# A change to a kernel

A Trainium2 kernel in raw Bass. Each change is traced through the code before it is run; then its result is given, and at the end why.

## The inputs

From the reference program:

~~~python
kernel_name = 'mk_adaln_d1_jaxref_r8_f7d8bc'
~~~

The reference program's inputs, by name, type and shape:

~~~text
L0_attn_x: float32 [16, 512, 128]
L0_attn_Win: float32 [128, 256]
L0_attn_bin_: float32 [256]
L0_attn_Bp: float32 [256, 16]
L0_attn_Cp: float32 [16, 256]
L0_attn_Dp: float32 [256]
L0_attn_Wout: float32 [256, 128]
L0_attn_bout: float32 [128]
L0_ffn_Wr: float32 [128, 8]
L0_ffn_br: float32 [8]
L0_ffn_W1: float32 [8, 128, 512]
L0_ffn_b1: float32 [8, 512]
L0_ffn_g1: float32 [8, 512]
L0_ffn_be1: float32 [8, 512]
L0_ffn_W2: float32 [8, 512, 128]
L0_ffn_b2: float32 [8, 128]
L0_ffn_g2: float32 [8, 128]
L0_ffn_be2: float32 [8, 128]
L0_c: float32 [16, 128]
L0_wmod: float32 [128, 768]
~~~

## The kernel

This version passes the check below. Parts that the changes do not touch are left out, as marked.

~~~python
from contextlib import ExitStack
import concourse.bass as bass
from concourse import mybir
def adaln_ssm_moe_kernel(nc, x_in, win_in, bin_in, bp_in, cp_in, dp_in, wout_in, bout_in, wr_in, br_in,
                         w1_in, b1_in, g1_in, be1_in, w2_in, b2_in, g2_in, be2_in, c_in, wmod_in, out):
    F32, F32R, BF16 = mybir.dt.float32, mybir.dt.float32r, mybir.dt.bfloat16
    I32, U32 = mybir.dt.int32, mybir.dt.uint32
    ALU = mybir.AluOpType
    ACT = mybir.ActivationFunctionType
    AX = mybir.AxisListType.X
    B, L, D = x_in.shape
    P = 128
    J = L // P
    T = B * L
    NT = T // P
    DI, NS = bp_in.shape
    CI = DI // P
    E, _, F = w1_in.shape
    CF = F // P
    TOPK = 2
    EPS = 1e-5
    DECAY = 0.9
    REGION = T + P
    EXPERT_TILES = TOPK * NT + E
    SPARE = E * REGION
    NSPARE = EXPERT_TILES - TOPK * NT
    ROW = D + 2
    NOWHERE = 65536.0
    assert D == P and EXPERT_TILES % 8 == 0 and B % 2 == 0
    x_v = x_in.rearrange("b l d -> (b l) d").rearrange("(n p) d -> p n d", p=P)
    out_v = out.rearrange("b l d -> (b l) d").rearrange("(n p) d -> p n d", p=P)
    rows_d = nc.dram_tensor("expert_rows", (SPARE + NSPARE * P, ROW), F32, kind="Internal").ap()
    results_d = nc.dram_tensor("expert_results", (TOPK * T, D), F32, kind="Internal").ap()
    results_v = results_d.rearrange("(n p k) d -> p n (k d)", p=P, k=TOPK)
    gates_d = nc.dram_tensor("gate_b_rows", (1, B * D), F32, kind="Internal").ap()
    with ExitStack() as ctx:
        def sb(name, shape, dt=F32):
            return ctx.enter_context(nc.sbuf_tensor(name, shape, dt))
        def sem(name):
            return ctx.enter_context(nc.semaphore(name))
        bank = [ctx.enter_context(nc.psum_tensor(f"bank{n}", [P, 512], F32)) for n in range(8)]
        X = sb("X", [P, NT, D])
        W1hi = sb("W1hi", [P, E, F], F32R)
        W1lo = sb("W1lo", [P, E, F], F32R)
        W2 = sb("W2", [P, E * CF, D])
        c2 = sb("c2", [P, E, D])
        g2 = sb("g2", [P, E, D])
        be2 = sb("be2", [P, E, D])
# ... lines 49 to 72 left out
        gb_abs = sb("gb_abs", [B, D])
        g1r = sb("g1r", [E * CF, P])
        be1r = sb("be1r", [E * CF, P])
        g1T = sb("g1T", [P, E * CF])
        g1m = sb("g1m", [P, E * CF])
        be1T = sb("be1T", [P, E * CF])
        spread = [sb(f"spread_{q}", [P, CF, P]) for q in range(2)]
        b1f = sb("b1f", [E, F])
        b1hi = sb("b1hi", [E, F], F32R)
        b1lo = sb("b1lo", [E, F], F32R)
        b1_parts = sb("b1_parts", [2, E, F], F32R)
        onesr = sb("onesr", [2, P], F32R)
        onesf = sb("onesf", [2, P])
        offs = sb("offs", [P, P], I32)
        ident = sb("ident", [P, P])
        before = sb("before", [P, P], BF16)
        ones = sb("ones", [P, P], BF16)
        decay = sb("decay", [P, L])
        eps = sb("eps", [P, 1])
        iota_e = sb("iota_e", [P, E])
        iota_ei = sb("iota_ei", [P, E], I32)
        base_e = sb("base_e", [P, E])
        token_i = sb("token_i", [P, NT], I32)
        token = sb("token", [P, NT])
        padding = sb("padding", [P, ROW])
        lead = sb("lead", [P, NT])
        n1 = [sb(f"n1_{q}", [P, J, D]) for q in range(2)]
        h1T = [sb(f"h1T_{q}", [P, L]) for q in range(2)]
        xi = [sb(f"xi_{q}", [P, CI, L]) for q in range(2)]
# ... lines 102 to 135 left out
        W1E = 2
        w1_raw = [t[:].rearrange("p e i -> p (e i)")[:, 0:W1E * F].rearrange("p (e f) -> p e f", e=W1E)
                  for t in (past, hop)]
        tile_e = sb("tile_e", [P, EXPERT_TILES])
        tile_hop = sb("tile_hop", [P, EXPERT_TILES])
        pe_experts = sb("pe_experts", [P, 4 + EXPERT_TILES], I32)
        dve_experts = sb("dve_experts", [P, 4 + EXPERT_TILES], I32)
        pool_experts = sb("pool_experts", [P, EXPERT_TILES], I32)
        tile_row = sb("tile_row", [P, EXPERT_TILES], I32)
        SLOTS = 4
        hrow = [rows[0][:, n, :] for n in range(SLOTS)]
        h3hi = [sb(f"h3hi_{q}", [P, P], F32R) for q in range(2)]
        h3lo = [sb(f"h3lo_{q}", [P, P], F32R) for q in range(2)]
        r = h1T
        rT = h2T
        stf = [sb(f"stf_{q}", [P, 6]) for q in range(2)]
# ... lines 152 to 162 left out
        gate = sb("gate", [P, TOPK, NT])
# ... lines 164 to 168 left out
        XL = B // 2
        x_loaded = [sem(f"x_loaded{n}") for n in range(XL)]
# ... lines 171 to 173 left out
        w2_loaded, gains_loaded, rows_loaded = (
            sem("w2_loaded"), sem("gains_loaded"), sem("rows_loaded"))
        b2_loaded = sem("b2_loaded")
# ... lines 177 to 185 left out
        (x1_ready, n2_ready, t2_done, h2T_ready, back_done, logit_done, rows_ready, logit_ready, best_ready,
         besti_ready, hot_ready, hots_ready, carry_ready, rank_done, place_ready, placed_ready, slot_ready,
         hotsum_ready, ids_ready) = [sem(n) for n in (
             "x1_ready", "n2_ready", "t2_done", "h2T_ready", "back_done", "logit_done", "rows_ready", "logit_ready",
             "best_ready", "besti_ready", "hot_ready", "hots_ready", "carry_ready", "rank_done", "place_ready",
             "placed_ready", "slot_ready", "hotsum_ready", "ids_ready")]
        mv_ready, ve_ready, guess_ready, nm_ready = [sem(n) for n in ("mv_ready", "ve_ready", "guess_ready", "nm_ready")]
        newton = [[sem(f"{what}{n}_ready") for what in ("sq", "hv", "rs")] for n in range(3)]
        stats_ready, first_stats_ready = sem("stats_ready"), sem("first_stats_ready")
        spread_ready = sem("spread_ready")
        bias_done, means_done, c2_ready, w2_ready = sem("bias_done"), sem("means_done"), sem("c2_ready"), sem("w2_ready")
        rows_stored = [sem(f"rows_stored{q}") for q in range(2)]
        count_done, table_step, table_ready, padding_stored = (
            sem("count_done"), sem("table_step"), sem("table_ready"), sem("padding_stored"))
        hrow_loaded = [sem(f"hrow_loaded{n}") for n in range(SLOTS)]
        (t3_done, h3hi_ready, h3lo_ready, h_done, r_ready, tr_done, rT_ready, y_done, stf_ready, v0_ready, v_ready, sty_ready,
         vg_ready, vs_ready, y_ready, targets_ready, target_ready) = [sem(n) for n in (
             "t3_done", "h3hi_ready", "h3lo_ready", "h_done", "r_ready", "tr_done", "rT_ready", "y_done", "stf_ready", "v0_ready",
             "v_ready", "sty_ready", "vg_ready", "vs_ready", "y_ready", "targets_ready", "target_ready")]
        mve_ready, sde_ready, rse_ready = sem("mve_ready"), sem("sde_ready"), sem("rse_ready")
        results_stored = [sem(f"results_stored{q}") for q in range(2)]
        gate_ready = sem("gate_ready")
# ... lines 208 to 212 left out
        PER = 16 * J * TOPK
        def on(i, n):
            return not isinstance(i, int) or 0 <= i < n
        FIRST1, LOOP1, LAST1 = -2, (6, B - 2), B + 2
        TURN = 8
        FIRST2, LOOP2, LAST2 = -1, (8, (EXPERT_TILES - 2) // TURN * TURN), EXPERT_TILES + 5
        assert B % 2 == 0 and E == B // 2
        def norms(s):
            return slice(0 if on(s - 1, EXPERT_TILES) else 1, 2 if on(s - 4, EXPERT_TILES) else 1)
        def run(engine, step, first, loop, last):
            for s in range(first, loop[0]):
                step(s, s % 2, s // 2)
            with engine.Fori(loop[0] // 2, loop[1] // 2) as pair:
                step(pair * 2, 0, pair)
                step(pair * 2 + 1, 1, pair)
            for s in range(loop[1], last + 1):
                step(s, s % 2, s // 2)
        def run_tiles(engine, step, name=None, experts=None, oldest=0):
            def load(start, count):
                if experts is None:
                    return None
                _, values = nc.values_load_multi_w_load_instructions(
                    experts[0:1, bass.ds(start + -oldest % 4, count)], engines=(name,), min_val=0, max_val=E - 1,
                    skip_runtime_bounds_check_because="a count of experts, cut off at E - 1")
                return values
            def peeled(begin, end):
                start = max(begin + oldest, 0)
                loaded = load(start, min(end + oldest + 2, EXPERT_TILES) - start)
                for s in range(begin, end):
                    step(s, s % TURN, lambda k: loaded[s + k - start])
            peeled(FIRST2, LOOP2[0])
            with engine.Fori(LOOP2[0] // TURN, LOOP2[1] // TURN) as turn:
                loaded = load(turn * TURN + oldest, TURN + 2)
                for n in range(TURN):
                    step(turn * TURN + n, n, lambda k: loaded[k - oldest + n])
            peeled(LOOP2[1], LAST2 + 1)
        def wide(ap):
            return ap.rearrange("p (o d) -> p o d", o=1)
        def tiles(b):
            return bass.ds(b * J, J)
        @block.sync
        def _(sp):
            sp.dma_start(c_sb[:], c_in).then_inc(mod_loaded, 16)
            sp.dma_start(wmod[:], wmod_in).then_inc(mod_loaded, 16)
            NX = NT // XL
            sp.dma_start(X[:, 0:NX, :], x_v[:, 0:NX, :]).then_inc(x_loaded[0], 16)
            sp.dma_start(win[:], win_in).then_inc(small_loaded, 16)
            sp.dma_start(wout[:], wout_in.rearrange("(c p) d -> p c d", p=P)).then_inc(small_loaded, 16)
            sp.dma_start(bp[:], bp_in.rearrange("(c p) s -> p c s", p=P)).then_inc(small_loaded, 16)
            sp.dma_start(cp[:], cp_in).then_inc(small_loaded, 16)
            sp.dma_start(bcol[:], bin_in.rearrange("(c p) -> p c", p=P), allow_slow_non_contiguous=True).then_inc(small_loaded, 16)
            sp.dma_start(dcol[:], dp_in.rearrange("(c p) -> p c", p=P), allow_slow_non_contiguous=True).then_inc(small_loaded, 16)
            sp.dma_start(boutc[:], bout_in.rearrange("(p o) -> p o", o=1), allow_slow_non_contiguous=True).then_inc(small_loaded, 16)
            sp.dma_start(wr[:], wr_in).then_inc(small_loaded, 16)
            sp.dma_start(br[:], br_in.rearrange("(o e) -> o e", o=1).broadcast_to([P, E])).then_inc(small_loaded, 16)
            sp.dma_start(g1r[:], g1_in.rearrange("e (c p) -> (e c) p", p=P)).then_inc(gains_loaded, 16)
            sp.dma_start(be1r[:], be1_in.rearrange("e (c p) -> (e c) p", p=P)).then_inc(gains_loaded, 16)
            sp.dma_start(b1f[:], b1_in).then_inc(gains_loaded, 16)
            sp.dma_start(X[:, NX:2 * NX, :], x_v[:, NX:2 * NX, :]).then_inc(x_loaded[1], 16)
            def on_every_partition(src):
                return src.rearrange("(o e) d -> o e d", o=1).broadcast_to([P, E, D])
            sp.dma_start(c2[:], on_every_partition(b2_in)).then_inc(b2_loaded, 16)
            sp.dma_start(W2[:], w2_in.rearrange("e (c p) d -> p (e c) d", p=P)).then_inc(w2_loaded, 16)
            for n in range(2, XL):
                sp.dma_start(X[:, n * NX:(n + 1) * NX, :], x_v[:, n * NX:(n + 1) * NX, :]).then_inc(x_loaded[n], 16)
            sp.dma_start(g2[:], on_every_partition(g2_in)).then_inc(rows_loaded, 16)
            sp.dma_start(be2[:], on_every_partition(be2_in)).then_inc(rows_loaded, 16)
            for n in range(E // W1E):
                if n >= 2:
                    sp.wait_ge(w1lo_ready, n - 1)
                sp.dma_start(w1_raw[n % 2], w1_in[n * W1E:(n + 1) * W1E].rearrange("e p f -> p e f")).then_inc(w1_loaded[n % 2], 16)
            sp.wait_ge(dve_setup, SETUP_GB)
            sp.dma_start(gates_d.rearrange("o (b d) -> (o b) d", b=B), gb_raw[:]).then_inc(gb_stored, 16)
            sp.wait_ge(gb_stored, 16)
            sp.dma_start(gb_rows[:], gates_d.rearrange("o (b d) -> o b d", b=B).broadcast_to([P, B, D])).then_inc(gb_loaded, 16)
            sp.wait_ge(dve_setup, SETUP_END)
            sp.wait_ge(act_setup, 2)
            sp.dma_start(b1_parts[0:1, :, :].bitcast(F32), b1hi[:].bitcast(F32)).then_inc(b1_stored, 16)
# ... lines 291 to 301 left out
            for q in range(2):
                sp.wait_ge(rows_stored[q], 16 * J * TOPK * (B // 2))
            def load_rows(i, n, first):
                start = sp.value_load(tile_row[0:1, bass.ds(i, 1)], min_val=0, max_val=SPARE + (NSPARE - 1) * P)
                if not first:
                    sp.wait_ge(t3_done, i - 3)
                    sp.wait_ge(targets_ready, i - 3)
                sp.dma_start(hrow[n], rows_d[bass.ds(start, P), :]).then_inc(hrow_loaded[n], 16)
# ... lines 310 to 316 left out
            def load_results(b, n):
                sp.dma_start(y01[n], results_v[:, tiles(b), :]).then_inc(y01_loaded[n], 16)
            def store_out(b):
                sp.wait_ge(o_ready, b + 1)
                sp.dma_start(out_v[:, tiles(b), :], X[:, tiles(b), :]).then_inc(out_stored, 16)
# ... lines 322 to 333 left out
        def _(pool):
# ... lines 335 to 341 left out
            for n in range(E // W1E):
# ... lines 343 to 345 left out
                pool.wait_ge(w1hi_ready, n + 1)
                nc.gpsimd.tensor_tensor(W1lo[:, part, :], w1_raw[n % 2], W1hi[:, part, :], ALU.subtract).then_inc(w1lo_ready, 1)
            def store_rows(b, q):
                pool.wait_ge(rows_ready, b + 1)
                pool.wait_ge(ids_ready, b + 1)
                pool.wait_ge(slot_ready, b + 1)
                pool.nop(nofuse=True)
                for j in range(J):
                    for k in range(TOPK):
                        nc.gpsimd.indirect_dma_start(
                            out=rows_d, out_offset=bass.IndirectOffsetOnAxis(ap=slot[q][:, j, k:k + 1], axis=0),
                            in_=rows[q][:, j, :], in_offset=None).then_inc(rows_stored[q], 16)
            with pool.Fori(0, B - 1, 2) as b:
                for q in range(2):
                    store_rows(b + q, q)
            def store_results(i, n, first, expert):
                q = n % 2
                pool.wait_ge(targets_ready, i + 1)
# ... lines 364 to 366 left out
                pool.wait_ge(vs_ready, i + 1)
                nc.gpsimd.tensor_tensor(wide(y[q][:]), wide(vs[q]), be2[:, bass.ds(expert, 1), :], ALU.add).then_inc(y_ready, 1)
                pool.wait_ge(target_ready, i + 1)
                pool.wait_ge(y_ready, i + 1)
# ... lines 371 to 374 left out
                ).then_inc(results_stored[q], 16)
            pool.wait_ge(rows_loaded, 32)
            pool.wait_ge(table_ready, 1)
            def turn_of_results(turn, peeled):
                _, expert = nc.values_load_multi_w_load_instructions(
                    pool_experts[0:1, bass.ds(turn * TURN, TURN)], engines=(mybir.EngineType.Pool,), min_val=0,
                    max_val=E - 1, skip_runtime_bounds_check_because="a count of experts, cut off at E - 1")
                for n in range(TURN):
                    store_results(turn * TURN + n, n, peeled and n < 2, expert[n])
# ... lines 384 to 386 left out
            with pool.Fori(0, B // 2) as pair:
                for q in range(2):
                    b = pair * 2 + q
                    pool.wait_ge(ygb_ready, b + 1)
                    nc.gpsimd.tensor_tensor(X[:, tiles(b), :], ygb[q][:], X[:, tiles(b), :], ALU.add).then_inc(o_ready, 1)
        @block.scalar
        def _(act):
            act.wait_ge(mod_loaded, 32)
            nc.scalar.activation(c_act[:], c_sb[:], ACT.Silu).then_inc(act_setup, 1)
            act.wait_ge(gains_loaded, 48)
            act.wait_ge(dve_setup, SETUP_PADDING)
            nc.scalar.activation(b1hi[:], b1f[:], ACT.Copy).then_inc(act_setup, 1)
            nc.scalar.activation(onesr[:], onesf[:], ACT.Copy).then_inc(act_setup, 1)
            act.wait_ge(dve_setup, SETUP_END)
            def normalise(b, dst, x_tiles, rs_, nm_, ready):
                for j in range(J):
                    ins = nc.scalar.activation(dst[:, j:j + 1, :], X[:, bass.ds(b * J + j, 1), :], ACT.Identity,
                                               bias=nm_[:, x_tiles + j:x_tiles + j + 1],
                                               scale=rs_[:, x_tiles + j:x_tiles + j + 1])
                ins.then_inc(ready, 1)
            def mixer_step(s, q, e):
                if on(s - 2, B):
                    act.wait_ge(nm_ready, s + 2)
                    normalise(s - 2, n2[q], 0, rs[1 - q], nm[1 - q], n2_ready)
                if on(s, B):
                    act.wait_ge(xi0_done, s + 1)
                    nc.scalar.activation(xi[q][:, 0, :], bank[1][:], ACT.Silu, bias=bcol[:, 0:1]).then_inc(xi0_ready, 1)
                    act.wait_ge(xi1_done, s + 1)
                    nc.scalar.activation(xi[q][:, 1, :], bank[2][:], ACT.Silu, bias=bcol[:, 1:2]).then_inc(xi1_ready, 1)
                if on(s - 2, B):
                    act.wait_ge(t2_done, s - 1)
                    nc.scalar.activation(h2T[q][:], bank[6][:], ACT.Identity, bias=mod[:, 3, bass.ds(s - 2, 1)],
                                         scale=mod[:, 4, bass.ds(s - 2, 1)]).then_inc(h2T_ready, 1)
                if on(s + 1, B):
                    act.wait_ge(nm_ready, s + 2)
                    normalise(s + 1, n1[1 - q], J, rs[1 - q], nm[1 - q], n1_ready)
                if on(s, B):
                    act.wait_ge(u_done, s + 1)
                    nc.scalar.activation(skip[q][:], bank[4][:], ACT.Identity, bias=ga_bout[:, bass.ds(s, 1)],
                                         scale=mod[:, 2, bass.ds(s, 1)]).then_inc(skip_ready, 1)
                if on(s + 1, B):
                    act.wait_ge(t1_done, s + 2)
                    nc.scalar.activation(h1T[1 - q][:], bank[0][:], ACT.Identity, bias=mod[:, 0, bass.ds(s + 1, 1)],
                                         scale=mod[:, 1, bass.ds(s + 1, 1)]).then_inc(h1T_ready, 1)
                    e1 = (s + 1) // 2 if isinstance(s, int) else e + q
                    if on(s - 1, B):
                        act.wait_ge(means_done if q == 0 else bias_done, e1)
                    column = (g1m if q == 0 else be1T)[:, bass.ds(e1 * CF, CF)]
                    nc.scalar.activation(spread[1 - q][:], column.rearrange("p (c o) -> p c o", o=1).broadcast_to([P, CF, P]),
                                         ACT.Copy).then_inc(spread_ready, 1)
                if on(s - 2, B):
                    act.wait_ge(back_done, s - 1)
                    if on(s - 4, B):
                        act.wait_ge(rows_stored[q], (s - 2 - q) * (PER // 2))
                    nc.scalar.activation(rows[q][:, :, 0:D], bank[6][:].rearrange("p (j d) -> p j d", j=J),
                                         ACT.Copy).then_inc(rows_ready, 1)
            run(act, mixer_step, FIRST1, LOOP1, LAST1)
            def expert_step(s, n, _):
                q = n % 2
                if on(s + 1, EXPERT_TILES):
                    act.wait_ge(t3_done, s + 2)
                    nc.scalar.activation(h3hi[1 - q][:], bank[7 - q][:, 0:P], ACT.Copy).then_inc(h3hi_ready, 1)
                if on(s, EXPERT_TILES):
                    act.wait_ge(h_done, s + 1)
                    nc.scalar.activation(r[q][:], bank[1 + q][:], ACT.Relu).then_inc(r_ready, 1)
                if on(s - 3, EXPERT_TILES):
                    act.wait_ge(v0_ready, s - 2)
                    if on(s - 5, EXPERT_TILES):
                        act.wait_ge(vg_ready, s - 4)
                    nc.scalar.activation(v[1 - q][:], v0[1 - q], ACT.Relu).then_inc(v_ready, 1)
                if on(s - 1, EXPERT_TILES):
                    act.wait_ge(tr_done, s)
                    nc.scalar.activation(rT[1 - q][:], bank[3 * q][:], ACT.Copy).then_inc(rT_ready, 1)
                if on(s - 6, EXPERT_TILES):
                    act.wait_ge(vg_ready, s - 5)
                    act.wait_ge(rse_ready, s - 2)
                    if on(s - 8, EXPERT_TILES):
                        act.wait_ge(y_ready, s - 7)
                    nc.scalar.activation(vs[q], vg[q][:], ACT.Copy, scale=rse[q][:, 1:2]).then_inc(vs_ready, 1)
                if on(s - 1, EXPERT_TILES) or on(s - 4, EXPERT_TILES):
                    both = norms(s)
                    act.wait_ge(mve_ready, s)
                    nc.scalar.activation(sde[q][:, both], mve[q][:, both, 1], ACT.Sqrt, bias=eps[:]).then_inc(sde_ready, 1)
            run_tiles(act, expert_step)
            nc.scalar.activation(gate[:, 0, :], lead[:], ACT.Sigmoid)
            nc.scalar.activation(gate[:, 1, :], lead[:], ACT.Sigmoid, scale=-1.0).then_inc(gate_ready, 1)
            act.wait_ge(gate_ready, 1)
            def gate_first(b, n, loaded, first):
                q = n % 2
                act.wait_ge(y01_loaded[n], loaded)
                if not first:
                    act.wait_ge(ysum_ready, b - 1)
                for j in range(J):
                    ins = nc.scalar.activation(y0g[q][:, j, :], y01[n][:, j, 0:D], ACT.Copy,
                                               scale=gate[:, 0, bass.ds(b * J + j, 1)])
                ins.then_inc(y0g_ready, 1)
# ... lines 483 to 488 left out
        def _(dve):
            vec = nc.vector
            done = [0]
            def mark(ins):
                ins.then_inc(dve_setup, 1)
                done[0] += 1
# ... lines 495 to 549 left out
            def mixer_step(s, q, e):
# ... lines 551 to 554 left out
                if on(a, B):
                    dve.wait_ge(z_done, s)
                    vec.tensor_tensor_scan(scan[p][:], decay[:], bank[3][:], 0.0, ALU.mult, ALU.add).then_inc(scan_ready, 1)
                if on(b, B):
                    if isinstance(b, int):
                        for n in range(XL):
                            if b * J * XL // NT == n or (b == LOOP1[0] + 1 and n > 0):
                                dve.wait_ge(x_loaded[n], 16)
                    for j in range(J):
                        ins = vec.bn_stats(st[q][:, J + j, :], X[:, bass.ds(b * J + j, 1), :])
                    ins.then_inc(first_stats_ready, 1)
                if on(c, B):
                    dve.wait_ge(logit_done, c + 1)
                    vec.tensor_tensor(logit[p][:], bank[7][:, 0:J * E].rearrange("p (j e) -> p j e", j=J),
                                      br[:].rearrange("p (o e) -> p o e", o=1).broadcast_to([P, J, E]),
                                      ALU.add).then_inc(logit_ready, 1)
                if on(a, B):
                    dve.wait_ge(skip_ready, s)
                    dve.wait_ge(scan_ready, s)
                    vec.scalar_tensor_tensor(mixT[p][:], scan[p][:], mod[:, 2, bass.ds(a, 1)], skip[p][:],
                                             ALU.mult, ALU.add).then_inc(mix_ready, 1)
                if on(c, B):
                    dve.wait_ge(logit_ready, c + 1)
# ... lines 578 to 594 left out
                if on(c, B):
# ... lines 596 to 604 left out
                    dve.wait_ge(hot_ready, c + 1)
                    vec.tensor_tensor(hots[p][:], hot[p][:, :, 0, :], hot[p][:, :, 1, :], ALU.add).then_inc(hots_ready, 1)
                    vec.tensor_copy(rows[p][:, :, D + 1], besti[p][:, :, 0]).then_inc(ids_ready, 1)
                if on(a, B):
                    xa = X[:, tiles(a), :]
                    dve.wait_ge(mix_done, s)
                    vec.tensor_tensor(xa, xa, bank[5][:].rearrange("p (j d) -> p j d", j=J), ALU.add).then_inc(x1_ready, 1)
                if on(a, B):
                    dve.wait_ge(x1_ready, s)
# ... lines 614 to 617 left out
                def square(n):
                    if any_norm:
                        dve.wait_ge(newton[n - 1][2] if n else guess_ready, s + 3)
                        vec.tensor_tensor(sq[q][:, both], rs[q][:, both], rs[q][:, both], ALU.mult).then_inc(newton[n][0], 1)
                def times_v(n):
                    if any_norm:
                        dve.wait_ge(newton[n][0], s + 3)
                        vec.scalar_tensor_tensor(hv[q][:, both], sq[q][:, both], -0.5, ve[q][:, both], ALU.mult,
                                                 ALU.mult).then_inc(newton[n][1], 1)
                def refine(n):
                    if any_norm:
                        dve.wait_ge(newton[n][1], s + 3)
                        vec.scalar_tensor_tensor(rs[q][:, both], hv[q][:, both], 1.5, rs[q][:, both], ALU.add,
                                                 ALU.mult).then_inc(newton[n][2], 1)
                def weights(ch):
                    if on(s, B) and q == 0 and ch == 0:
                        if isinstance(s, int) and s == 0:
                            dve.wait_ge(b2_loaded, 16)
                        dve.wait_ge(bias_done, e + 1)
                        vec.tensor_tensor(c2[:, bass.ds(e, 1), :], bank[0][:, 0:D].rearrange("p (o d) -> p o d", o=1),
                                          c2[:, bass.ds(e, 1), :], ALU.add).then_inc(c2_ready, 1)
                    if on(s, B) and q == 1:
                        if ch == 0:
                            dve.wait_ge(means_done, e + 1)
                        w = W2[:, bass.ds(e * CF + ch, 1), :]
                        ins = vec.scalar_tensor_tensor(
                            w, w, g1T[:, bass.ds(e * CF + ch, 1)], bank[0][:, 0:D].rearrange("p (o d) -> p o d", o=1),
                            ALU.mult, ALU.subtract)
                        if ch == CF - 1:
                            ins.then_inc(w2_ready, 1)
                if on(a, B):
                    dve.wait_ge(stats_ready, s)
                    dve.nop(nofuse=True)
                    for j in range(J):
                        ins = vec.bn_aggr(mv[q][:, j, :], st[q][:, j, :])
                    ins.then_inc(mv_ready, 1)
                if on(c, B):
                    dve.wait_ge(hots_ready, c + 1)
                    vec.tensor_reduce(hotsum[p][:], hots[p][:].rearrange("p j e -> p e j"), axis=AX,
                                      op=ALU.add).then_inc(hotsum_ready, 1)
                if any_norm:
                    dve.wait_ge(mv_ready, s + 3)
                    vec.tensor_scalar(ve[q][:, both], mv[q][:, both, 1], EPS, None, ALU.add).then_inc(ve_ready, 1)
                weights(0)
                if any_norm:
                    dve.wait_ge(ve_ready, s + 3)
                    vec.tensor_scalar(rs[q][:, both].bitcast(I32), ve[q][:, both].bitcast(I32), -0.5, float(0x5F3759DF),
                                      ALU.mult, ALU.add).then_inc(guess_ready, 1)
                weights(1)
                square(0)
                weights(2)
                times_v(0)
                weights(3)
                refine(0)
                if on(c, B):
                    dve.wait_ge(rank_done, c + 1)
                    vec.tensor_tensor(place[p][:], bank[7][:, J * E:2 * J * E].rearrange("p (j e) -> p j e", j=J),
                                      base_e[:].rearrange("p (o e) -> p o e", o=1).broadcast_to([P, J, E]),
                                      ALU.add).then_inc(place_ready, 1)
                square(1)
                if on(c, B):
                    dve.wait_ge(hotsum_ready, c + 1)
                    vec.tensor_tensor(carry[:], carry[:], hotsum[p][:], ALU.add).then_inc(carry_ready, 1)
                times_v(1)
                if on(c, B):
# ... lines 683 to 688 left out
                if on(c, B):
                    dve.wait_ge(placed_ready, c + 1)
                    with nc.allow_low_precision(reason="one whole number below 2**24 and zeros"):
                        vec.tensor_reduce(slot[p][:], placed[p][:], axis=AX, op=ALU.add).then_inc(slot_ready, 1)
                times_v(2)
                refine(2)
# ... lines 695 to 700 left out
            def link(ins):
                ins.then_inc(table_step, 1)
                ticks[0] += 1
                dve.wait_ge(table_step, ticks[0])
# ... lines 705 to 711 left out
            link(vec.tensor_tensor_scan(ends[:], ones_e[:], nt_f[:], 0.0, ALU.mult, ALU.add))
            dve.wait_ge(w1lo_ready, E // W1E)
            for e in range(E):
                vec.tensor_scalar(past[:, e, :], it_f[:], ends[:, e:e + 1], None, ALU.is_ge)
# ... lines 716 to 718 left out
            link(vec.tensor_reduce(tile_hop[:], hop[:].rearrange("p e i -> p i e"), axis=AX, op=ALU.add))
            vec.tensor_scalar(pe_experts[:, 2:2 + EXPERT_TILES], tile_e[:], float(E - 1), None, ALU.min)
            vec.tensor_scalar(pool_experts[:], tile_e[:], float(E - 1), None, ALU.min)
            vec.tensor_scalar(dve_experts[:, 1:1 + EXPERT_TILES], tile_e[:], float(E - 1), None, ALU.min)
            vec.scalar_tensor_tensor(tile_row[:], it_f[:], float(P), tile_hop[:], ALU.mult, ALU.add).then_inc(table_ready, 1)
            dve.wait_ge(table_ready, 1)
            dve.wait_ge(rows_loaded, 32)
            def target_of(i, n):
                dve.wait_ge(hrow_loaded[n], (i + SLOTS - n) * 4)
                vec.scalar_tensor_tensor(targets[:, bass.ds(i, 1)], hrow[n][:, D + 1:D + 2], tile_e[:, bass.ds(i, 1)],
                                         hrow[n][:, D:D + 1], ALU.not_equal, ALU.add).then_inc(targets_ready, 1)
            def expert_step(s, n, expert):
                q, p = n % 2, 1 - n % 2
                if on(s - 3, EXPERT_TILES):
                    e3 = expert(-3)
                    dve.wait_ge(y_done, s - 2)
                    dve.wait_ge(rse_ready, s - 2)
                    vec.scalar_tensor_tensor(wide(v0[p]), wide(bank[4 + p][:, 0:D]), rse[q][:, 0:1],
                                             c2[:, bass.ds(e3, 1), :], ALU.mult, ALU.add).then_inc(v0_ready, 1)
                if on(s - 2, EXPERT_TILES) or on(s - 5, EXPERT_TILES):
                    both = norms(s - 1)
                    dve.wait_ge(sde_ready, s - 1)
                    if on(s - 7, EXPERT_TILES):
                        dve.wait_ge(vs_ready, s - 6)
                    vec.reciprocal(rse[p][:, both], sde[p][:, both]).then_inc(rse_ready, 1)
                if on(s - 5, EXPERT_TILES):
                    e = expert(-5)
                    vec.scalar_tensor_tensor(wide(vg[p][:]), wide(v[p][:]), mve[p][:, 1, 0:1], g2[:, bass.ds(e, 1), :],
                                             ALU.subtract, ALU.mult).then_inc(vg_ready, 1)
                if on(s + 1, EXPERT_TILES):
                    dve.wait_ge(h3hi_ready, s + 2)
                    vec.tensor_tensor(h3lo[p][:], bank[6 + p][:, 0:P], h3hi[p][:], ALU.subtract).then_inc(h3lo_ready, 1)
                if on(s - 4, EXPERT_TILES):
                    dve.wait_ge(v_ready, s - 3)
                    dve.nop(nofuse=True)
                    vec.bn_stats(sty[q][:], v[q][:]).then_inc(sty_ready, 1)
                if on(s - 1, EXPERT_TILES):
                    dve.wait_ge(r_ready, s)
                    dve.nop(nofuse=True)
                    vec.bn_stats(stf[p][:], r[p][:]).then_inc(stf_ready, 1)
                if on(s - 4, EXPERT_TILES):
                    dve.wait_ge(sty_ready, s - 3)
                    dve.nop(nofuse=True)
                    ins = vec.bn_aggr(mve[q][:, 1, :], sty[q][:])
                if on(s + 1, EXPERT_TILES):
                    target_of(s + 1, (n + 1) % SLOTS)
                if on(s - 1, EXPERT_TILES):
                    dve.wait_ge(stf_ready, s)
                    dve.nop(nofuse=True)
                    ins = vec.bn_aggr(mve[q][:, 0, :], stf[p][:])
                if on(s - 1, EXPERT_TILES) or on(s - 4, EXPERT_TILES):
                    ins.then_inc(mve_ready, 1)
            run_tiles(dve, expert_step, mybir.EngineType.DVE, dve_experts, -5)
            dve.wait_ge(gate_ready, 1)
            dve.wait_ge(gb_loaded, 16)
            def sums(b, n, first):
                q = n % 2
                dve.wait_ge(y0g_ready, b + 1)
                for j in range(J):
                    ins = vec.scalar_tensor_tensor(ysum[q][:, j, :], y01[n][:, j, D:2 * D], gate[:, 1, bass.ds(b * J + j, 1)],
                                                   y0g[q][:, j, :], ALU.mult, ALU.add)
                ins.then_inc(ysum_ready, 1)
                dve.wait_ge(ysum_ready, b + 1)
                if not first:
                    dve.wait_ge(o_ready, b - 1)
                vec.tensor_tensor(ygb[q][:], ysum[q][:], gb_rows[:, bass.ds(b, 1), :].broadcast_to([P, J, D]),
                                  ALU.mult).then_inc(ygb_ready, 1)
# ... lines 786 to 791 left out
        def _(pe):
# ... lines 793 to 797 left out
            for n in range(5):
                mm(bank[1][:, n * B:(n + 1) * B], wmod[:, n * D:(n + 1) * D], cT[:], start=True, stop=True)
            mm(bank[2][0:B, 0:D], cT[:], wmod[:, 5 * D:6 * D], start=True, stop=True).then_inc(pe_setup, 1)
            pe.wait_ge(small_loaded, 16 * 9)
            for ch in range(CI):
# ... lines 803 to 805 left out
            tr(bank[4][:, 0:E * CF], g1r[:], ident[0:E * CF, 0:E * CF])
            tr(bank[4][:, E * CF:2 * E * CF], be1r[:], ident[0:E * CF, 0:E * CF]).then_inc(pe_setup, 1)
            pe.wait_ge(dve_setup, SETUP_END)
            def transpose_batch(to, of):
                for j in range(J):
                    ins = tr(bank[to][:, j * P:(j + 1) * P], of(j), ident[:])
                return ins
            def mixer_step(s, q, e):
                p = 1 - q
                if on(s, B):
                    pe.wait_ge(h1T_ready, s + 1)
                    mm(bank[1][:], win[:, 0:P], h1T[q][:], start=True, stop=True).then_inc(xi0_done, 1)
                    mm(bank[2][:], win[:, P:2 * P], h1T[q][:], start=True, stop=True).then_inc(xi1_done, 1)
                    if isinstance(s, int) and s == 0:
                        pe.wait_ge(w2_loaded, 16)
                    pe.wait_ge(spread_ready, s + 1)
                    for ch in range(CF):
                        ins = mm(bank[0][:, 0:D].rearrange("p (o d) -> p o d", o=1),
                                 spread[q][:, ch, :], W2[:, bass.ds(e * CF + ch, 1), :],
                                 start=(ch == 0), stop=(ch == CF - 1))
                    ins.then_inc(bias_done if q == 0 else means_done, 1)
                if on(s - 1, B):
                    pe.wait_ge(mix_ready, s)
                    transpose_batch(5, lambda j: mixT[p][:, j * P:(j + 1) * P]).then_inc(mix_done, 1)
                if on(s - 2, B):
                    pe.wait_ge(n2_ready, s - 1)
                    if on(s - 3, B):
                        pe.wait_ge(rows_ready, s - 2)
                    transpose_batch(6, lambda j: n2[q][:, j, :]).then_inc(t2_done, 1)
                if on(s - 3, B):
# ... lines 836 to 843 left out
                    mm(acc, ones[:], carry[:].rearrange("p (o e) -> p o e", o=1).broadcast_to([P, J, E]),
                       start=False, stop=True).then_inc(rank_done, 1)
                if on(s, B):
                    pe.wait_ge(xi0_ready, s + 1)
                    mm(bank[3][:], wz[:, 0, :], xi[q][:, 0, :], start=True, stop=False)
                    pe.wait_ge(xi1_ready, s + 1)
                    mm(bank[3][:], wz[:, 1, :], xi[q][:, 1, :], start=False, stop=True).then_inc(z_done, 1)
                    mm(bank[4][:], wu[:, 0, :], xi[q][:, 0, :], start=True, stop=False)
                    mm(bank[4][:], wu[:, 1, :], xi[q][:, 1, :], start=False, stop=True).then_inc(u_done, 1)
                if on(s + 1, B):
                    pe.wait_ge(n1_ready, s + 2)
                    if on(s, B):
                        pe.wait_ge(c2_ready if q == 0 else w2_ready, e + 1)
                    transpose_batch(0, lambda j: n1[p][:, j, :]).then_inc(t1_done, 1)
                if on(s - 2, B):
                    pe.wait_ge(h2T_ready, s - 1)
                    if on(s - 3, B):
                        pe.wait_ge(place_ready, s - 2)
                    for j in range(J):
                        ins = mm(bank[7][:, j * E:(j + 1) * E], h2T[q][:, j * P:(j + 1) * P], wr[:], start=True, stop=True)
                    ins.then_inc(logit_done, 1)
                    transpose_batch(6, lambda j: h2T[q][:, j * P:(j + 1) * P]).then_inc(back_done, 1)
            run(pe, mixer_step, FIRST1, LOOP1, LAST1)
            pe.wait_ge(carry_ready, B)
            pe.wait_ge(place_ready, B)
            mm(bank[7][:, 0:E], ones[:], carry[:], start=True, stop=True).then_inc(count_done, 1)
            pe.wait_ge(w1lo_ready, E // W1E)
            pe.wait_ge(b1_stored, 32)
            pe.wait_ge(table_ready, 1)
            def expert_step(s, n, expert):
                q, p = n % 2, 1 - n % 2
                if on(s + 1, EXPERT_TILES):
                    row_slot = (n + 1) % SLOTS
                    pe.wait_ge(hrow_loaded[row_slot], (s + 1 + SLOTS - row_slot) * 4)
                    tr(bank[6 + p][:, 0:P], hrow[row_slot][:, 0:D], ident[:]).then_inc(t3_done, 1)
                if on(s, EXPERT_TILES):
                    e = expert(0)
                    h = bank[1 + q][:].rearrange("p (o f) -> p o f", o=1)
                    pe.wait_ge(h3lo_ready, s + 1)
                    if on(s - 2, EXPERT_TILES):
                        pe.wait_ge(r_ready, s - 1)
                    mm(h, onesr[:], b1_parts[:, bass.ds(e, 1), :], start=True, stop=False)
                    mm(h, h3hi[q][:], W1hi[:, bass.ds(e, 1), :], start=False, stop=False)
                    mm(h, h3hi[q][:], W1lo[:, bass.ds(e, 1), :], start=False, stop=False)
                    mm(h, h3lo[q][:], W1hi[:, bass.ds(e, 1), :], start=False, stop=True).then_inc(h_done, 1)
                if on(s - 1, EXPERT_TILES):
                    pe.wait_ge(r_ready, s)
                    for ch in range(CF):
                        ins = tr(bank[3 * q][:, ch * P:(ch + 1) * P], r[p][:, ch * P:(ch + 1) * P], ident[:])
                    ins.then_inc(tr_done, 1)
                if on(s - 2, EXPERT_TILES):
                    e2 = expert(-2)
                    acc = bank[4 + q][:, 0:D].rearrange("p (o d) -> p o d", o=1)
                    pe.wait_ge(rT_ready, s - 1)
                    if on(s - 4, EXPERT_TILES):
                        pe.wait_ge(v0_ready, s - 3)
                    for ch in range(CF):
                        ins = mm(acc, rT[q][:, ch * P:(ch + 1) * P], W2[:, bass.ds(e2 * CF + ch, 1), :],
                                 start=(ch == 0), stop=(ch == CF - 1))
                    ins.then_inc(y_done, 1)
            run_tiles(pe, expert_step, mybir.EngineType.PE, pe_experts, -2)
SETUP_PADDING, SETUP_CT, SETUP_GB, SETUP_END = 2, 3, 7, 12
_INS = ['L0_attn_x', 'L0_attn_Win', 'L0_attn_bin_', 'L0_attn_Bp', 'L0_attn_Cp', 'L0_attn_Dp', 'L0_attn_Wout',
        'L0_attn_bout', 'L0_ffn_Wr', 'L0_ffn_br', 'L0_ffn_W1', 'L0_ffn_b1', 'L0_ffn_g1', 'L0_ffn_be1', 'L0_ffn_W2',
        'L0_ffn_b2', 'L0_ffn_g2', 'L0_ffn_be2', 'L0_c', 'L0_wmod']
def kernel(**inputs):
# ... lines 910 to 914 left out
    for name in _INS:
        a = _np.ascontiguousarray(inputs[name])
        arrays[f"in_{name}"] = a
        args.append(nc.dram_tensor(f"in_{name}", a.shape, mybir.dt.from_np(a.dtype), kind="ExternalInput").ap())
    shape = tuple(inputs['L0_attn_x'].shape)
    args.append(nc.dram_tensor("out_x", shape, mybir.dt.float32, kind="ExternalOutput").ap())
# ... lines 921 to 924 left out
~~~

## The check

Each version is built for the chip and then run in the instruction-level simulator with its race detector on. The run must end, and the outputs must be finite and agree with the reference within bounds. A version can fail by a data race, a semaphore race, a deadlock, NaN or inf, wrong values, a read of memory that it has not written, or a refusal by the build. The simulator fills memory that was never written with NaN and refuses most reads of bytes that still belong to an earlier tile.

## Change 1, to the kernel above

~~~diff
--- before.py
+++ after.py
@@ -76,7 +76,6 @@
         g1T = sb("g1T", [P, E * CF])
         g1m = sb("g1m", [P, E * CF])
         be1T = sb("be1T", [P, E * CF])
-        spread = [sb(f"spread_{q}", [P, CF, P]) for q in range(2)]
         b1f = sb("b1f", [E, F])
         b1hi = sb("b1hi", [E, F], F32R)
         b1lo = sb("b1lo", [E, F], F32R)
@@ -89,6 +88,7 @@
         ones = sb("ones", [P, P], BF16)
         decay = sb("decay", [P, L])
         eps = sb("eps", [P, 1])
+        root_of_eps = sb("root_of_eps", [P, 1])
         iota_e = sb("iota_e", [P, E])
         iota_ei = sb("iota_ei", [P, E], I32)
         base_e = sb("base_e", [P, E])
@@ -142,6 +142,7 @@
         dve_experts = sb("dve_experts", [P, 4 + EXPERT_TILES], I32)
         pool_experts = sb("pool_experts", [P, EXPERT_TILES], I32)
         tile_row = sb("tile_row", [P, EXPERT_TILES], I32)
+        spread = [[t[:, m, :].rearrange("p (c o) -> p c o", c=CF) for m in range(2)] for t in xi]
         SLOTS = 4
         hrow = [rows[0][:, n, :] for n in range(SLOTS)]
         h3hi = [sb(f"h3hi_{q}", [P, P], F32R) for q in range(2)]
@@ -192,9 +193,8 @@
         mv_ready, ve_ready, guess_ready, nm_ready = [sem(n) for n in ("mv_ready", "ve_ready", "guess_ready", "nm_ready")]
         newton = [[sem(f"{what}{n}_ready") for what in ("sq", "hv", "rs")] for n in range(3)]
         stats_ready, first_stats_ready = sem("stats_ready"), sem("first_stats_ready")
-        spread_ready = sem("spread_ready")
-        bias_done, means_done, c2_ready, w2_ready = sem("bias_done"), sem("means_done"), sem("c2_ready"), sem("w2_ready")
         rows_stored = [sem(f"rows_stored{q}") for q in range(2)]
+        spread_ready, sums_done, c2_ready, w2_ready = sem("spread_ready"), sem("sums_done"), sem("c2_ready"), sem("w2_ready")
         count_done, table_step, table_ready, padding_stored = (
             sem("count_done"), sem("table_step"), sem("table_ready"), sem("padding_stored"))
         hrow_loaded = [sem(f"hrow_loaded{n}") for n in range(SLOTS)]
@@ -271,16 +271,20 @@
             sp.dma_start(X[:, NX:2 * NX, :], x_v[:, NX:2 * NX, :]).then_inc(x_loaded[1], 16)
             def on_every_partition(src):
                 return src.rearrange("(o e) d -> o e d", o=1).broadcast_to([P, E, D])
-            sp.dma_start(c2[:], on_every_partition(b2_in)).then_inc(b2_loaded, 16)
-            sp.dma_start(W2[:], w2_in.rearrange("e (c p) d -> p (e c) d", p=P)).then_inc(w2_loaded, 16)
-            for n in range(2, XL):
-                sp.dma_start(X[:, n * NX:(n + 1) * NX, :], x_v[:, n * NX:(n + 1) * NX, :]).then_inc(x_loaded[n], 16)
-            sp.dma_start(g2[:], on_every_partition(g2_in)).then_inc(rows_loaded, 16)
-            sp.dma_start(be2[:], on_every_partition(be2_in)).then_inc(rows_loaded, 16)
-            for n in range(E // W1E):
+            def load_w1(n):
                 if n >= 2:
                     sp.wait_ge(w1lo_ready, n - 1)
                 sp.dma_start(w1_raw[n % 2], w1_in[n * W1E:(n + 1) * W1E].rearrange("e p f -> p e f")).then_inc(w1_loaded[n % 2], 16)
+            load_w1(0)
+            load_w1(1)
+            for n in range(2, XL):
+                sp.dma_start(X[:, n * NX:(n + 1) * NX, :], x_v[:, n * NX:(n + 1) * NX, :]).then_inc(x_loaded[n], 16)
+            for n in range(2, E // W1E):
+                load_w1(n)
+            sp.dma_start(W2[:], w2_in.rearrange("e (c p) d -> p (e c) d", p=P)).then_inc(w2_loaded, 16)
+            sp.dma_start(c2[:], on_every_partition(b2_in)).then_inc(b2_loaded, 16)
+            sp.dma_start(g2[:], on_every_partition(g2_in)).then_inc(rows_loaded, 16)
+            sp.dma_start(be2[:], on_every_partition(be2_in)).then_inc(rows_loaded, 16)
             sp.wait_ge(dve_setup, SETUP_GB)
             sp.dma_start(gates_d.rearrange("o (b d) -> (o b) d", b=B), gb_raw[:]).then_inc(gb_stored, 16)
             sp.wait_ge(gb_stored, 16)
@@ -428,12 +432,6 @@
                     act.wait_ge(t1_done, s + 2)
                     nc.scalar.activation(h1T[1 - q][:], bank[0][:], ACT.Identity, bias=mod[:, 0, bass.ds(s + 1, 1)],
                                          scale=mod[:, 1, bass.ds(s + 1, 1)]).then_inc(h1T_ready, 1)
-                    e1 = (s + 1) // 2 if isinstance(s, int) else e + q
-                    if on(s - 1, B):
-                        act.wait_ge(means_done if q == 0 else bias_done, e1)
-                    column = (g1m if q == 0 else be1T)[:, bass.ds(e1 * CF, CF)]
-                    nc.scalar.activation(spread[1 - q][:], column.rearrange("p (c o) -> p c o", o=1).broadcast_to([P, CF, P]),
-                                         ACT.Copy).then_inc(spread_ready, 1)
                 if on(s - 2, B):
                     act.wait_ge(back_done, s - 1)
                     if on(s - 4, B):
@@ -441,6 +439,18 @@
                     nc.scalar.activation(rows[q][:, :, 0:D], bank[6][:].rearrange("p (j d) -> p j d", j=J),
                                          ACT.Copy).then_inc(rows_ready, 1)
             run(act, mixer_step, FIRST1, LOOP1, LAST1)
+            act.wait_ge(ids_ready, B)
+            nc.scalar.activation(gate[:, 0, :], lead[:], ACT.Sigmoid)
+            nc.scalar.activation(gate[:, 1, :], lead[:], ACT.Sigmoid, scale=-1.0).then_inc(gate_ready, 1)
+            with act.Fori(0, E // 2) as pair:
+                for q in range(2):
+                    e = pair * 2 + q
+                    for to, column in zip(spread[q], (be1T, g1m)):
+                        ins = nc.scalar.activation(
+                            to, column[:, bass.ds(e * CF, CF)].rearrange("p (c o) -> p c o", o=1).broadcast_to([P, CF, P]), ACT.Copy)
+                    ins.then_inc(spread_ready, 1)
+                act.wait_ge(sums_done, pair * 2 + 2)
+            nc.scalar.activation(root_of_eps[:], eps[:], ACT.Sqrt)
             def expert_step(s, n, _):
                 q = n % 2
                 if on(s + 1, EXPERT_TILES):
@@ -468,9 +478,6 @@
                     act.wait_ge(mve_ready, s)
                     nc.scalar.activation(sde[q][:, both], mve[q][:, both, 1], ACT.Sqrt, bias=eps[:]).then_inc(sde_ready, 1)
             run_tiles(act, expert_step)
-            nc.scalar.activation(gate[:, 0, :], lead[:], ACT.Sigmoid)
-            nc.scalar.activation(gate[:, 1, :], lead[:], ACT.Sigmoid, scale=-1.0).then_inc(gate_ready, 1)
-            act.wait_ge(gate_ready, 1)
             def gate_first(b, n, loaded, first):
                 q = n % 2
                 act.wait_ge(y01_loaded[n], loaded)
@@ -629,22 +636,6 @@
                         dve.wait_ge(newton[n][1], s + 3)
                         vec.scalar_tensor_tensor(rs[q][:, both], hv[q][:, both], 1.5, rs[q][:, both], ALU.add,
                                                  ALU.mult).then_inc(newton[n][2], 1)
-                def weights(ch):
-                    if on(s, B) and q == 0 and ch == 0:
-                        if isinstance(s, int) and s == 0:
-                            dve.wait_ge(b2_loaded, 16)
-                        dve.wait_ge(bias_done, e + 1)
-                        vec.tensor_tensor(c2[:, bass.ds(e, 1), :], bank[0][:, 0:D].rearrange("p (o d) -> p o d", o=1),
-                                          c2[:, bass.ds(e, 1), :], ALU.add).then_inc(c2_ready, 1)
-                    if on(s, B) and q == 1:
-                        if ch == 0:
-                            dve.wait_ge(means_done, e + 1)
-                        w = W2[:, bass.ds(e * CF + ch, 1), :]
-                        ins = vec.scalar_tensor_tensor(
-                            w, w, g1T[:, bass.ds(e * CF + ch, 1)], bank[0][:, 0:D].rearrange("p (o d) -> p o d", o=1),
-                            ALU.mult, ALU.subtract)
-                        if ch == CF - 1:
-                            ins.then_inc(w2_ready, 1)
                 if on(a, B):
                     dve.wait_ge(stats_ready, s)
                     dve.nop(nofuse=True)
@@ -658,16 +649,12 @@
                 if any_norm:
                     dve.wait_ge(mv_ready, s + 3)
                     vec.tensor_scalar(ve[q][:, both], mv[q][:, both, 1], EPS, None, ALU.add).then_inc(ve_ready, 1)
-                weights(0)
                 if any_norm:
                     dve.wait_ge(ve_ready, s + 3)
                     vec.tensor_scalar(rs[q][:, both].bitcast(I32), ve[q][:, both].bitcast(I32), -0.5, float(0x5F3759DF),
                                       ALU.mult, ALU.add).then_inc(guess_ready, 1)
-                weights(1)
                 square(0)
-                weights(2)
                 times_v(0)
-                weights(3)
                 refine(0)
                 if on(c, B):
                     dve.wait_ge(rank_done, c + 1)
@@ -722,6 +709,19 @@
             vec.tensor_scalar(dve_experts[:, 1:1 + EXPERT_TILES], tile_e[:], float(E - 1), None, ALU.min)
             vec.scalar_tensor_tensor(tile_row[:], it_f[:], float(P), tile_hop[:], ALU.mult, ALU.add).then_inc(table_ready, 1)
             dve.wait_ge(table_ready, 1)
+            dve.wait_ge(b2_loaded, 16)
+            with dve.Fori(0, E // 2) as pair:
+                for q in range(2):
+                    e = pair * 2 + q
+                    dve.wait_ge(sums_done, e + 1)
+                    vec.tensor_tensor(c2[:, bass.ds(e, 1), :], wide(bank[1 + q][:, 0:D]), c2[:, bass.ds(e, 1), :],
+                                      ALU.add).then_inc(c2_ready, 1)
+                    for ch in range(CF):
+                        w = W2[:, bass.ds(e * CF + ch, 1), :]
+                        ins = vec.scalar_tensor_tensor(w, w, g1T[:, bass.ds(e * CF + ch, 1)], wide(bank[3 + q][:, 0:D]),
+                                                       ALU.mult, ALU.subtract)
+                    ins.then_inc(w2_ready, 1)
+            dve.wait_ge(c2_ready, E)
             dve.wait_ge(rows_loaded, 32)
             def target_of(i, n):
                 dve.wait_ge(hrow_loaded[n], (i + SLOTS - n) * 4)
@@ -816,14 +816,6 @@
                     pe.wait_ge(h1T_ready, s + 1)
                     mm(bank[1][:], win[:, 0:P], h1T[q][:], start=True, stop=True).then_inc(xi0_done, 1)
                     mm(bank[2][:], win[:, P:2 * P], h1T[q][:], start=True, stop=True).then_inc(xi1_done, 1)
-                    if isinstance(s, int) and s == 0:
-                        pe.wait_ge(w2_loaded, 16)
-                    pe.wait_ge(spread_ready, s + 1)
-                    for ch in range(CF):
-                        ins = mm(bank[0][:, 0:D].rearrange("p (o d) -> p o d", o=1),
-                                 spread[q][:, ch, :], W2[:, bass.ds(e * CF + ch, 1), :],
-                                 start=(ch == 0), stop=(ch == CF - 1))
-                    ins.then_inc(bias_done if q == 0 else means_done, 1)
                 if on(s - 1, B):
                     pe.wait_ge(mix_ready, s)
                     transpose_batch(5, lambda j: mixT[p][:, j * P:(j + 1) * P]).then_inc(mix_done, 1)
@@ -852,8 +844,6 @@
                     mm(bank[4][:], wu[:, 1, :], xi[q][:, 1, :], start=False, stop=True).then_inc(u_done, 1)
                 if on(s + 1, B):
                     pe.wait_ge(n1_ready, s + 2)
-                    if on(s, B):
-                        pe.wait_ge(c2_ready if q == 0 else w2_ready, e + 1)
                     transpose_batch(0, lambda j: n1[p][:, j, :]).then_inc(t1_done, 1)
                 if on(s - 2, B):
                     pe.wait_ge(h2T_ready, s - 1)
@@ -867,6 +857,22 @@
             pe.wait_ge(carry_ready, B)
             pe.wait_ge(place_ready, B)
             mm(bank[7][:, 0:E], ones[:], carry[:], start=True, stop=True).then_inc(count_done, 1)
+            pe.wait_ge(w2_loaded, 16)
+            def column_sums(e, q, first):
+                pe.wait_ge(spread_ready, e + 1)
+                if not first:
+                    pe.wait_ge(w2_ready, e - 1)
+                for to, columns in zip((bank[1 + q], bank[3 + q]), spread[q]):
+                    for ch in range(CF):
+                        ins = mm(wide(to[:, 0:D]), columns[:, ch, :], W2[:, bass.ds(e * CF + ch, 1), :],
+                                 start=(ch == 0), stop=(ch == CF - 1))
+                ins.then_inc(sums_done, 1)
+            for q in range(2):
+                column_sums(q, q, True)
+            with pe.Fori(1, E // 2) as pair:
+                for q in range(2):
+                    column_sums(pair * 2 + q, q, False)
+            pe.wait_ge(w2_ready, E)
             pe.wait_ge(w1lo_ready, E // W1E)
             pe.wait_ge(b1_stored, 32)
             pe.wait_ge(table_ready, 1)
~~~

### Trace

1. Hunks in order.
 - `spread` loses its own buffers and becomes views of `xi[0]` and `xi[1]`. `root_of_eps` is added. `bias_done` and `means_done` merge into `sums_done`.
 - SP: the `W1` loads move ahead of the later `X` loads. `W2`, `c2`, `g2` and `be2` come after them.
 - ACT: the spread copy leaves `mixer_step`. After the mixer come the gates, a `Fori` writing `spread`, and a dummy Sqrt. The gate block before `gate_first` goes, with its wait.
 - DVE: `weights(0..3)` leave `mixer_step`, with waits on `b2_loaded`, `bias_done` and `means_done`. A `Fori` after the table updates `c2` and `W2` from banks 1 to 4.
 - PE: the sums in bank 0 leave the mixer, with waits on `w2_loaded`, `spread_ready`, `c2_ready` and `w2_ready`. `column_sums` runs after `count_done`.

2. Shapes of the views. `bank[1+q][:]` holds F columns and `bank[1][:]` holds L columns, so both are 512 and CF = 4. `t[:, m, :]` is [P, 512] and becomes [P, 4, 128]; `xi` has CI = 2 planes, matching m = 0, 1. `columns[:, ch, :]` is [128, 128] F32 in SBUF, legal as the stationary operand.

3. Does ACT overwrite `xi` while PE still reads it? The last reader printed is the `bank[4]` pair at s = B-1, ending in `u_done`. ACT at s = B-1 runs `act.wait_ge(u_done, s + 1)`, which is B. The Trainium skill states that matmuls complete in program order, so all earlier reads of both `xi` buffers are finished.

4. SP order. `load_w1(n)` for n = 2 waits for `w1lo_ready` 1, and Pool produces that from `w1_loaded` and `w1hi_ready` (its producer is left out). PE first needs `w2_loaded` after the mixer, and DVE needs `b2_loaded` after the table. Nothing printed in the W1 split needs `W2`, so no cycle is visible.

5. The new loops. ACT writes spread[0] and spread[1], reaching `spread_ready` 1 and 2, then waits for `sums_done` 2. PE runs e = 0 into banks 1 and 3, and e = 1 into banks 2 and 4. DVE waits for `sums_done` e+1, updates `c2`, then four `W2` slices, and reaches `w2_ready` e+1. At e = 2 PE waits for `w2_ready` 1, so banks 1 and 3 have been read; at e = 3 it waits for 2. ACT in trip 1 rewrites both buffers after `sums_done` 2. In the last trip PE leaves on `w2_ready` E, before `h` writes banks 1 and 2. Counts agree and there is no cycle.

6. Banks at entry to `column_sums`. Banks 1 and 2 were read before `xi0_ready` and `xi1_ready`, which PE awaited. Banks 3 and 4 were read by the scan and the skip at B-1; both precede `mix_ready` B, awaited by PE at s = B. Ordered. Each DVE operation takes one PSUM tensor input, which is legal.

7. `gate` without its wait. ACT writes both planes, then increments `spread_ready`; PE waits on that and increments `sums_done`, which ACT awaits before `gate_first`. The read-after-write is ordered that way. The writer of `lead` is left out (within `mixer_step`), so its place before `ids_ready` cannot be shown. `root_of_eps` has no reader, and `eps` is setup data.

8. Removed PE waits and bank 0. `transpose_batch(0, ...)` at s overwrites what ACT reads into `h1T` for batch s. PE at s has already waited `h1T_ready` s+1, whose increment is on that read. Closed.

9. Removed DVE waits: which buffers did they also guard? DVE at step s writes `rs[q]`: first the guess, `vec.tensor_scalar(rs[q][:, both].bitcast(I32), ...)`, then each refine. ACT at step s-1 reads that same `rs[q]` as `rs[1 - q]`, in `normalise(s - 3, ...)` and in `normalise(s, n1[...], J, ...)`. A write-after-read order from ACT to DVE is therefore needed at every step.

10. A middle trip, s = 6. DVE has a = 5 and waits `skip_ready` 6. ACT increments this at its step 5, after `normalise(6, ...)` in the same queue, and the skill calls ScalarE a strict FIFO. The reads are finished before the guess. The same wait serves s = 1: a = 0, `skip_ready` 1, incremented by ACT at step 0 after `normalise(1)`.

11. First trips. `rs[0]` is written at s = -2, with `nm_ready` 1 at the end. ACT at s = -1 (q = 1) waits `nm_ready` s+2 = 1 and runs `normalise(0, n1[0], J, rs[0], nm[0])`, reading columns J to 2J-1. DVE at s = 0 (q = 0) writes `rs[0]` again, for b = 2. The counts `z_done, s` and `skip_ready, s` place a at s-1, so a = -1 and both waits are skipped; c is off as well. `both` is defined in left-out lines, but with only b active the statistics being refined are the ones from columns J onward, those that ACT reads.

12. What ordered step 0 before? `weights(0)` stood directly before the guess and, at s = 0, q = 0, ran `dve.wait_ge(bias_done, e + 1)`, which is 1. PE gives `bias_done` 1 after `pe.wait_ge(h1T_ready, 1)`, and ACT gives that after `normalise(0)`. The removed line thus closed this hazard at s = 0.

13. Does any remaining line replace it? DVE waits printed for s = 0 are `x_loaded[1]` (a DMA), `mv_ready`, `ve_ready`, `guess_ready` and the `newton` semaphores, all from DVE itself. None descends from an ACT read in step -1. ACT could be held after `nm_ready` 1 while DVE goes through step -1 (which uses `rs[1]`) and into step 0. The same holds for `nm[0]` at the end of step 0. Lines 551 to 554, 578 to 594 and 695 to 700 are left out; on the printed lines nothing orders the two accesses.

14. The tail. At s = B, a = B-1 still waits `skip_ready` B. Beyond that neither a nor b is active, so no norm writes remain. The gap is confined to step 0.

15. Forecast. Spaces, counts, banks and the new loops close. The fault met first is at step 0 of the mixer: DVE rewriting `rs[0]` against ACT's scale reads for batch 0, unordered once `bias_done` is no longer awaited. Timing alone would probably keep the values right, so a race report is more likely than wrong numbers. What remains open is a wait in left-out lines.

Verdict before the run: it fails with a data race (chance of passing: 30 in 100).

### Result

The version failed with a data race.

~~~text
RaceCondition: Single-core race (core 0)
WRITE(rs_0) without proper synchronization with prior op READ(rs_0) which is Activation instruction #4, but this WRITE is only synchronized with Activation instructions through #2.
Prior Instruction I-1024 : ACT Activation wait:S[nm_ready]>=1 out=[dt.float32@n1_0_set:[[512, 128], [1, 128]]] in=[dt.float32@X_set:[[8192, 128], [1, 128]], dt.float32@nm_0_set+4:[[8, 128], [1, 1]], dt.float32@rs_0_set+4:[[8, 128], [1, 1]], 0] func=ActivationFunctionType.Identity 
Current Instruction I-2198 : DVE TensorScalarPtr wait:S[ve_ready]>=3 out=[dt.int32@rs_0_set+4:[[8, 128], [1, 4]]] in=[dt.int32@ve_0_set+4:[[8, 128], [1, 4]], -0.5, 1597463007] op0=AluOpType.mult reverse0=False op1=AluOpType.add reverse1=False apply_transpose=False is_tensor_scalar_addr=False is_scalar_tensor_tensor=False is_tensor_tensor_scan=False negate_second_output=False  update:S[guess_ready]++1
~~~

## Trying a fix

Steps 11 to 13 found it: `nm_ready`>=1 marks ACT's read of `rs_0` (#4), `ve_ready`>=3 marks DVE's guess at s = 0, synchronized only through #2. DVE must await `n1_ready` 1, which also covers the later `nm[0]` write; from s = 1 `skip_ready` serves.

~~~diff
--- before.py
+++ after.py
@@ -652,4 +652,6 @@
                 if any_norm:
                     dve.wait_ge(ve_ready, s + 3)
+                    if isinstance(s, int) and s == 0:
+                        dve.wait_ge(n1_ready, 1)
                     vec.tensor_scalar(rs[q][:, both].bitcast(I32), ve[q][:, both].bitcast(I32), -0.5, float(0x5F3759DF),
                                       ALU.mult, ALU.add).then_inc(guess_ready, 1)
~~~

`n1_ready` 1 is on the last activation of `normalise(0)`, so both reads precede the guess. That activation needs only `nm_ready` 1 from step -2, so no cycle forms, and its later increments follow the counted one on ACT. The remaining risk is a second fault hidden so far: the writer of `lead`, an alias of `xi`, or the W1 loads in left-out lines. A pass is more likely than not. Chance of passing: 77 in 100.

The patched version passed the check.

The run confirms that the wait orders the guess at s = 0 after ACT's reads, with nothing of the change given up; the patched version was not run on a chip. It cures the fault. "DVE must await `n1_ready` 1" is too strong: `h1T_ready` 1 follows the same reads on ACT. "needs only `nm_ready` 1" omits ACT's set-up waits, such as `dve_setup`, which close no cycle. The `nm[0]` cover was not tested alone.

## Why change 1 failed

The removed `weights(0)` held `dve.wait_ge(bias_done, e + 1)`, which DVE ran before the guess; the `c2` add and the wait on `ve_ready` stood between them. At s = 0 that semaphore descended, through PE and `h1T_ready`, from ACT's `normalise` of batch 0.

The rule comes from the message and the code: a write must follow the completed read. The Trainium skill says engines run in parallel and synchronise only by semaphores, so a chip could give ACT a wrong scale if it lagged; not run.

The trace in hindsight. Steps 11 to 13 decided it, and they hold.

One line of step 1 is too wide: only `load_w1(0)` and `load_w1(1)` move ahead of the later `X` loads, while the loads from n = 2 on stay behind them. Nothing in the forecast rests on it.

Step 11 rested on `both`, whose definition is left out; the offset +4 and four columns in the message support it. The doubt in step 13 about left-out lines is settled for the guess. The `nm[0]` hazard there is not named by the message; in the patched version the same `n1_ready` wait precedes that write. Step 7's question about `lead` stays open in print, though the patched version kept those lines and passed.

To carry over. When work is moved out of a software-pipelined loop, list what each removed wait ordered transitively for neighbouring buffers, and recheck the first trips, where the guards switch off the other waits.
